# A change to a kernel

A Trainium2 kernel in raw Bass. Each change is traced through the code before it is run; then its result is given, and at the end why.

## The inputs

From the reference program:

~~~python
kernel_name = 'mk_hybrid_d1_jaxref_r8_098fc5'
~~~

The reference program's inputs, by name, type and shape:

~~~text
L0_attn_a_x: float32 [2, 1024, 128]
L0_attn_a_w_in: float32 [384, 128]
L0_attn_a_kernel_offsets: float32 [16, 16]
L0_attn_a_kernel_amplitudes: float32 [16, 16]
L0_attn_a_kernel_sharpness: float32 [16, 16]
L0_attn_b_W_in: float32 [128, 772]
L0_attn_b_conv_w: float32 [4, 512]
L0_attn_b_conv_b: float32 [512]
L0_attn_b_dt_bias: float32 [4]
L0_attn_b_A_log: float32 [4]
L0_attn_b_D: float32 [4]
L0_attn_b_norm_w: float32 [256]
L0_attn_b_W_out: float32 [256, 128]
L0_ffn_router_w: float32 [64, 128]
L0_ffn_correction_bias: float32 [64]
L0_ffn_up_w: float32 [64, 128, 64]
L0_ffn_down_w: float32 [64, 64, 128]
L0_ffn_shared_up_w: float32 [128, 256]
L0_ffn_shared_down_w: float32 [256, 128]
~~~

## The kernel

This version passes the check below. Parts that the changes do not touch are left out, as marked.

~~~python
import math
import struct
from contextlib import ExitStack
import concourse.bass as bass
from concourse import mybir
ALU = mybir.AluOpType
ACT = mybir.ActivationFunctionType
AX_X = mybir.AxisListType.X
F32 = mybir.dt.float32
BF16 = mybir.dt.bfloat16
F16 = mybir.dt.float16
F32R = mybir.dt.float32r
P = 128
D = 128
T = 2048
NT = T // P
BANK = 512
NQ = T // BANK
QT = BANK // P
LN_EPS = 1e-5
class Chain:
    def __init__(self, eng, sem, base=0):
        self.eng, self.sem, self.base, self.n = eng, sem, base, 0
# ... lines 24 to 27 left out
    def sync(self):
        self.eng.wait_ge(self.sem, self.base + self.n)
# ... lines 30 to 36 left out
    def sb(self, name, shape, dt=F32, ctx=None):
        return (ctx or self.ctx).enter_context(self.nc.sbuf_tensor(name, shape, dt))
# ... lines 39 to 50 left out
def allot_constants(m):
    m.ident = m.sb("ident", [P, P])
    m.identb = m.sb("identb", [P, P], BF16)
    m.flip_sum = m.sb("flip_sum", [P, 64], F16)
    m.pick = m.sb("pick", [P, 4, 9])
    m.upto = m.sb("upto", [P, P])
    m.after = m.sb("after", [P, P])
# ... lines 58 to 69 left out
def constants_turn(m, pool):
    nc = m.nc
    for t in (m.identb, m.flip_sum, m.pick):
# ... lines 73 to 76 left out
    pool_select(m, m.flip_sum[:], [[1, 64]], -63, ALU.not_equal, 1.0, 1).then_inc(m.turn_made, 1)
    pool.wait_ge(m.turn_made, 6)
    pool_select(m, m.flip_sum[:], [[1, 64]], -127, ALU.not_equal, 1.0, 1).then_inc(m.turn_made, 1)
# ... lines 80 to 86 left out
class LayerNorm:
    def __init__(self, m, tag, xn, xnT, bank):
        self.m, self.xn, self.xnT, self.bank = m, xn, xnT, bank
# ... lines 90 to 128 left out
    def tensor_quarter(self, pe, q):
# ... lines 130 to 132 left out
        for k in range(QT):
            last = self.m.nc.tensor.transpose(self.bank(q)[:, k * P:(k + 1) * P],
                                              self.xn[:, QT * q + k, :], self.m.ident[:])
        last.then_inc(self.turned, 1)
E_ALL = 64
# ... lines 138 to 149 left out
QH = NQ // HALVES
# ... lines 151 to 153 left out
HID_SLOTS = 4
# ... lines 155 to 164 left out
def weave(main, side):
    side = iter(side)
    due = next(side, None)
    for k, _ in enumerate(main):
        while due is not None and due <= k + 1:
            due = next(side, None)
    while due is not None:
# ... lines 172 to 196 left out
class Router:
# ... lines 198 to 201 left out
    def load(self, eng, router_w, correction_bias):
        eng.dma_start(self.rw[:], router_w).then_inc(self.rw_in, 16)
        eng.dma_start(self.cbias[:], correction_bias.rearrange("(a e) -> a e", a=1).broadcast_to([P, E_ALL])
                      ).then_inc(self.cbias_in, 16)
class FfnHead:
    def __init__(self, m, tag, b, tiles, router, xh, xl, c_rows, banks, plan, entry=None, spare=False):
# ... lines 208 to 211 left out
        self.before = None
# ... lines 213 to 220 left out
    def enter(self, eng, key):
        if key in self.entry:
            eng.wait_ge(*self.entry[key])
# ... lines 224 to 228 left out
    def tensor_program(self, pe):
        m, nc, t, at, router = self.m, self.m.nc, self.t, self.plan, self.router
        for j in range(QH):
            yield at.turn[j]
            pe.wait_ge(self.norm.norm, QT * (j + 1))
            self.enter(pe, "turn")
            for k in range(QT):
                last = nc.tensor.transpose(self.turn_bank[j][:, k * P:(k + 1) * P], t.xn[:, QT * j + k, :], m.ident[:])
            last.then_inc(self.turned, 1)
        for k in range(HT // 2):
            yield at.logits[k]
            if k == 0:
                pe.wait_ge(self.xnT_ready, QH)
                if self.before is None:
# ... lines 243 to 246 left out
            for tile in (2 * k, 2 * k + 1):
                last = nc.tensor.matmul(self.logit_bank[:, tile * E_ALL:(tile + 1) * E_ALL],
                                        t.xnT[:, tile * P:(tile + 1) * P], router.rwT[:], start=True, stop=True)
        last.then_inc(self.logits_ready, 1)
        yield at.newton + 8
        pe.wait_ge(self.rc_ready, 1)
        for k in range(QT):
            last = nc.tensor.transpose(self.c_bank[:, k * P:(k + 1) * P], t.rc[:, k, :, :].rearrange("p a e -> p (a e)"),
                                       m.ident[:])
        last.then_inc(self.rcT_done, 1)
    def scalar_program(self, a):
        nc, t, at = self.m.nc, self.t, self.plan
        yield at.var
        self.norm.scalar_root(a)
        yield at.score
# ... lines 262 to 270 left out
        yield at.root
        a.wait_ge(self.c_ready, 1)
        nc.scalar.activation(t.root, t.masked, ACT.Sqrt).then_inc(self.root_ready, 1)
    def pool_program(self, pool):
        if not self.spare:
            return
        nc, t, at = self.m.nc, self.t, self.plan
        for j in range(QH):
            yield at.turn[j]
            cols = slice(j * BANK, (j + 1) * BANK)
# ... lines 281 to 285 left out
    def vector_program(self, v):
        nc, t, at, router = self.m.nc, self.t, self.plan, self.router
        tt, ts = nc.vector.tensor_tensor, nc.vector.tensor_scalar
        yield at.var
        self.enter(v, "var")
        self.norm.vector_variance(v, 0)
        yield at.rows[0]
# ... lines 293 to 295 left out
        yield at.rows[1]
        self.norm.vector_rows(v, self.b * HT + QT, QT)
        for j in range(QH):
            cols = slice(j * BANK, (j + 1) * BANK)
            yield at.turn[j]
# ... lines 301 to 304 left out
            if not self.spare:
                yield at.turn[j] + 1
# ... lines 307 to 310 left out
        yield at.logits[0]
        if self.before is None:
# ... lines 313 to 316 left out
        place = at.route
        def more():
            nonlocal place
            place += at.every
# ... lines 321 to 323 left out
        if self.before is None:
# ... lines 325 to 386 left out
        place = at.newton
# ... lines 388 to 401 left out
        yield at.newton + 9
# ... lines 403 to 415 left out
def moe_ffn(m, tag, router_w, correction_bias, c_rows, first_done=False, out=None):
    nc = m.nc
    with ExitStack() as stage:
        m.stage = stage
        def sb(name, shape, dt=F32):
            return m.sb(f"{tag}_{name}", shape, dt, stage)
# ... lines 422 to 434 left out
        tiles = HeadTiles(sb, sb("xn", [P, HT, D])[:], sb("xnT", [D, TH])[:], [four[:, k, :, :] for k in range(4)])
# ... lines 436 to 464 left out
        def pe_units(pe):
            def up(unit):
                n, cols = unit.n, slice(unit.j * BANK, (unit.j + 1) * BANK)
# ... lines 468 to 471 left out
                for k, (w, x) in enumerate(((m.wu_h, xh[unit.b]), (m.wu_h, xl[unit.b]), (m.wu_l, xh[unit.b]))):
                    last = nc.tensor.matmul(hid[:, n % HID_SLOTS, :], w[:, unit.pp, :], x[:, cols],
                                            start=(k == 0), stop=(k == 2))
                last.then_inc(u.up_done, 1)
            def down(unit):
# ... lines 477 to 480 left out
                for k, (w, x) in enumerate(((m.wd_h, act_h), (m.wd_h, act_l), (m.wd_l, act_h))):
                    last = nc.tensor.matmul(acc[:, unit.j, :], w[:, unit.pp, :], x[:, s, :],
                                            start=(unit.pp == 0 and k == 0), stop=(unit.pp == NPAIRS - 1 and k == 2),
                                            skip_group_check=True)
                last.then_inc(u.down_done, 1)
# ... lines 486 to 493 left out
        def pe_tail(pe):
            for q in range(NQ):
                yield tail_place(q) + 4
                pe.wait_ge(u.outT_ready, q + 1)
                for k in range(QT):
                    last = nc.tensor.transpose(misc[:, q % QH, k * P:(k + 1) * P], outT[:, q % QH, k * P:(k + 1) * P],
                                               m.ident[:])
                last.then_inc(u.out_turned, 1)
# ... lines 502 to 530 left out
        def dve_units(v):
            for unit in map(Unit, range(ALL_UNITS)):
# ... lines 533 to 536 left out
                if k is None:
# ... lines 538 to 545 left out
        def dve_tail(v):
            for q in range(NQ):
# ... lines 548 to 551 left out
                if out is None:
# ... lines 553 to 555 left out
            if out is None:
                v.wait_ge(u.stats_taken, NT)
        def stage_program(head, units, tail, eng):
            def side():
                yield from head(heads[1], eng)
                yield from tail(eng)
            if heads[0]:
                run(head(heads[0], eng))
            weave(units(eng), side())
        with nc.Block() as block:
            @block.sync
            def _(sp):
# ... lines 568 to 574 left out
                if out is None:
# ... lines 576 to 591 left out
HD = D // HEADS
KERNELS = 16
BATCH = 2
L = T // BATCH
LT = L // P
G4 = 4
HEAD_GROUPS = HEADS // G4
ITERS = BATCH * HEAD_GROUPS
PIECES = 3
TERMS = ((0, 1), (0, 2), (0, 0), (1, 0), (2, 0), (1, 1))
QK_ROWS = len(TERMS) * HD
HALF = P // 2
MAX_W = 2 * L - P
COL_W = 2 * L - HALF
CHUNKS = 4
CW = COL_W // CHUNKS
STEPS = 2 * LT
ALL_STEPS = STEPS * ITERS
SLOTS = 3
OUT_COLS = G4 * (HD + 1)
# ... lines 612 to 615 left out
MAXIMA = G4 * LT // 2
# ... lines 617 to 621 left out
def step_columns(s, u):
    lh, mb = s // LT, LT - 1 - s % LT
    return lh * BANK - mb * P - u * HALF + L - HALF
class Pair:
    def __init__(self, n):
        self.n, self.phase, p = n, n // PHASE_PAIRS, n % PHASE_PAIRS
        self.it, self.lh = self.phase // 2, self.phase % 2
        self.b, self.g = self.it % BATCH, self.it // BATCH
        self.hp, self.lbq, self.mh = p // 8, p % 8 // 2, p % 2
        self.lb = self.lh * (LT // 2) + self.lbq
        self.last = p == PHASE_PAIRS - 1
def pairs_of_step(S):
    return [n for n in (AHEAD + 2 * S, AHEAD + 2 * S + 1) if n < PHASE_PAIRS * PHASES]
def phase_turned_in(S):
    return S // LT + 1 if S % LT == LT - 2 and S // LT + 1 < PHASES else None
def phase_out_in(S):
    return S // LT - 1 if S % LT == 2 and S >= LT else None
class Slots:
    def __init__(self):
# ... lines 641 to 645 left out
        for S in range(ALL_STEPS):
            pairs = pairs_of_step(S)
            if phase_out_in(S) is not None:
                self.take(("out", phase_out_in(S)), 1)
            for n in pairs[:1]:
                self.take(("pair", n), 2)
            if phase_turned_in(S) is not None:
                self.take(("maxima", phase_turned_in(S)), 1)
            for n in pairs[1:]:
# ... lines 655 to 657 left out
        self.out_bank = self.pairs_over % SLOTS
        self.others = [k for k in range(SLOTS) if k != self.out_bank]
# ... lines 660 to 663 left out
    def out(self, phase):
        at = self.start["out", phase]
        return (self.out_bank, at) if at >= self.pairs_over else (at % SLOTS, at + 1 - SLOTS)
class RowNorm:
    def __init__(self, m, tag, xn, t0, n, first=0):
        self.m, self.xn, self.tiles, self.first = m, xn, range(t0, t0 + n), first
        self.cut = slice(t0, t0 + n)
# ... lines 671 to 709 left out
def attention(m, x, w_in, offsets, amplitudes, sharpness, up_w, down_w, shared_up_w, shared_down_w,
              router_w, correction_bias, c_rows, early):
    nc = m.nc
    with ExitStack() as stage:
        before = ExitStack()
        m.stage = before
        def pre(name, shape, dt=F32):
            return m.sb(f"at_{name}", shape, dt, before)
        def sb(name, shape, dt=F32):
            return m.sb(f"at_{name}", shape, dt, stage)
        def sem(name):
            return m.sem(f"at_{name}")
        kd = nc.dram_tensor("k_parts", [HEADS, QK_ROWS, T], BF16).ap()
        qd = nc.dram_tensor("q_parts", [HEADS, QK_ROWS, T], BF16).ap()
        bias_d = nc.dram_tensor("bias_rows", [2, HEADS, 2 * L], F16).ap()
        bias_lo, bias_hi = (bias_d[k] for k in range(2))
        s1 = m.ps("at_rows", [P, SLOTS, BANK], ctx=stage)
        s2 = m.ps("at_cols", [P, 2, 2, BANK], ctx=stage)
        pv = m.ps("at_pv", [P, BANK], ctx=stage)
        xn, xnT = pre("xn", [P, NT, D]), pre("xnT", [D, T])
        wraw, wT = pre("wraw", [P, 3, D]), pre("wT", [D, 3, D])
        HG = HEADS * KERNELS // P
        off, amp, shp = pre("off", [P, HG]), pre("amp", [P, HG]), pre("shp", [P, HG])
        gau = pre("gau", [P, HG, 2 * L])
        ramp_i = gau[:, 0, :].bitcast(mybir.dt.int32)
        amp_mask, amp_of = pre("amp_mask", [P, HG, 2 * HEADS]), pre("amp_of", [P, HG, 2 * HEADS])
        b_hi, b_lo = pre("b_hi", [P, BANK], F16), pre("b_lo", [P, BANK], F16)
        parts = pre("parts", [P, BATCH, 2, PIECES, L], BF16)
        norms = [RowNorm(m, f"at{b}", xn, b * LT, LT) for b in range(BATCH)]
        before.close()
        allot_weights(m)
        m.x0 = [m.sb(f"x0_{k}", [D, TH], F32R, early) for k in ("high", "low")]
        m.stage = stage
        v_nat = sb("v_nat", [P, NT, D])
        q_st = sb("q_stack", [P, BATCH, 2, 2, BANK], BF16)
        k_st = sb("k_stack", [P, BATCH, 2, L], BF16)
        vst = sb("v_stack", [P, BATCH, LT, G4, 32])
        two_ones, warm = sb("two_ones", [32, P]), sb("warm", [P, 1])
        t_col = sb("table_cols", [P, G4, COL_W], F16)
        t_max = sb("table_max", [P, G4, MAX_W], F16)
        prob = sb("prob", [P, 2, G4, BANK])
        ramp = t_max[:].rearrange("p h n -> p (h n)")[:, 0:4 * L].bitcast(F32)
        rest, whole = prob[:, 0, :, :], prob[:, 1, :, :]
        raw = sb("raw_weights", [P, 2, 2, WCOLS])
        mx = sb("maxima", [P, MAXIMA, 2])
        mtop = sb("mtop", [P, 3, MAXIMA])
        negm = sb("negm", [P, 2, PIECES, HP_MAXIMA], BF16)
        negT = sb("negT", [PIECES * MAXIMA, P], BF16)
        oT = sb("oT", [P, BANK])
        rden = sb("rden", [P, QT, G4])
        onorm = sb("onorm", [P, QT, G4, HD])
        w_loaded, small_loaded = sem("w_loaded"), sem("small_loaded")
        x_in = [sem(f"x_in{q}") for q in range(NQ)]
        turned, xnT_ready = sem("turned"), sem("xnT_ready")
        w_turned, w_ready = sem("w_turned"), sem("w_ready")
        ramp_made, square_ready, gauss_ready = sem("ramp_made"), sem("square_ready"), sem("gauss_ready")
        mask_made, amp_ready, signs = sem("mask_made"), sem("amp_ready"), sem("signs_ready")
        bias_ready, b_hi_ready, b_lo_ready = sem("bias_ready"), sem("b_hi_ready"), sem("b_lo_ready")
        b_hi_out, b_lo_out = sem("b_hi_out"), sem("b_lo_out")
        proj_done, proj_read = sem("proj_done"), sem("proj_read")
        whole_ready, rest_ready = sem("whole_ready"), sem("rest_ready")
        high_first, high_ready = sem("high_first"), sem("high_ready")
        mid_ready, low_ready = sem("mid_ready"), sem("low_ready")
        stored = [sem("parts_out0"), sem("parts_out1")]
        v_done, v_copied = sem("v_done"), sem("v_copied")
        ones_made, ones_in = sem("ones_made"), sem("ones_in")
        vst_preset, v_ready = sem("vst_preset"), sem("v_ready")
        rest_out = sem("parts_out_rest")
        stack_in = [sem("stack_in_even"), sem("stack_in_odd")]
        max_tab_in = [sem(f"max_tab_in{hp}") for hp in range(2)]
        tab_in = [sem(f"tab_in{c}") for c in range(CHUNKS)]
        fills, slots_free = sem("slots_filled"), sem("slots_free")
        m_order, negm_ready = sem("m_order"), sem("negm_ready")
        max_in = [sem("max_in_low"), sem("max_in_high")]
        cols_ready, exp_done, pv_done = sem("cols_ready"), sem("exp_done"), sem("pv_done")
        oT_ready, o_order, x_added = sem("oT_ready"), sem("o_order"), sem("x_added")
        stats_taken = sem("stats_taken")
        raw_in = [sem("raw_in_even"), sem("raw_in_odd")]
        raw_high, raw_low = sem("raw_high"), sem("raw_low")
        slots = Slots()
        router = Router(m, sb, "at")
        tiles = HeadTiles(sb, v_nat[:, 0:HT, :], v_nat[:, HT:NT, :].rearrange("p t d -> p (t d)"),
                          [raw[:, i, j, :].rearrange("p (t e) -> p t e", e=E_ALL) for i in range(2) for j in range(2)])
        free = [s1[:, k, :] for k in slots.others]
        entry = {"var": (stats_taken, LT), "rows": (v_ready, ITERS), "turn": (slots_free, slots.pairs_over),
                 "score": (raw_low, 2 * len(WEIGHT_STEPS))}
        head = FfnHead(m, "f1", 0, tiles, router, m.x0[0][:], m.x0[1][:], c_rows, (free, free[1], free[0]),
                       AMONG_STEPS, entry, spare=True)
        KINDS = 2 * NQ
        STORES = 2 * PIECES
        FIRST_STACK = 16 * 6
        MORE_STACK = 16 * 8
        def stack_count(g):
            return FIRST_STACK + MORE_STACK * g
        def proj_bank(n):
            return s2[:, n % 4 // 2, n % 2, :]
        def v_bank(g):
            return pv[:] if g == 0 else proj_bank(g - 1)
        def part(n, piece):
            q = n // 2
            return parts[:, q // 2, n % 2, piece, q % 2 * BANK:(q % 2 + 1) * BANK]
        def takes(s, c):
            return step_columns(s, 1) < (c + 1) * CW and step_columns(s, 0) + BANK > c * CW
        chunk_ends = [max(s for s in range(STEPS) if takes(s, c)) for c in range(CHUNKS)]
        chunk_starts = [min(s for s in range(STEPS) if takes(s, c)) for c in range(CHUNKS)]
        def store_piece(eng, b, kind, piece, cut, out):
            at = [r for r, term in enumerate(TERMS) if term[1 - kind] == piece]
            step = at[1] - at[0] if len(at) > 1 else 1
            rows = (kd, qd)[kind][:, :, b * L:(b + 1) * L].rearrange("h (d r) l -> (h d) r l", d=HD)
            src = parts[cut, b, kind, piece, :].unsqueeze(1).broadcast_to([cut.stop - cut.start, len(at), L])
            eng.dma_start(rows[cut, at[0]:at[-1] + 1:step, :], src).then_inc(out, 16)
        def store_bias(eng, to, b_rows, out, c):
            eng.dma_start(to[:, c * BANK:(c + 1) * BANK], b_rows[32 * c:32 * c + HEADS, :]).then_inc(out, 16)
        def toeplitz(row, h0, nh, parts, c0, n):
            a = row[h0:h0 + nh, c0:c0 + n]
            return bass.AP(tensor=a.tensor, offset=a.offset, ap=[[1, parts], [2 * L, nh], [1, n]])
        def load_max_tables(eng, g, hp):
            for h in (2 * hp, 2 * hp + 1):
                eng.dma_start(t_max[:, h:h + 1, :],
                              toeplitz(bias_hi, G4 * g + h, 1, P, 0, MAX_W)).then_inc(max_tab_in[hp], 16)
        def load_table(eng, g, c):
            for r, row in ((0, bias_hi), (HALF, bias_lo)):
                eng.dma_start(t_col[r:r + HALF, :, c * CW:(c + 1) * CW],
                              toeplitz(row, G4 * g, G4, HALF, c * CW, CW)).then_inc(tab_in[c], 16)
        def load_q(eng, g, b, lh):
            for j in range(2):
                c0 = b * L + lh * BANK
                eng.dma_start(q_st[HALF * j:HALF * j + QK_ROWS, b, lh, :, :],
                              qd[G4 * g + j:G4 * g + G4:2, :, c0:c0 + BANK].rearrange("h r l -> r h l")
                              ).then_inc(stack_in[b], 16)
        def send_maxima(eng, phase, halves=(0, 1)):
            eng.wait_ge(slots_free, slots.end["maxima", phase])
            b, lh = phase // 2 % 2, phase % 2
            for j in halves:
                r = HALF * j + QK_ROWS
                n = PIECES * HP_MAXIMA
                eng.dma_start(q_st[r:r + PIECES, b, lh, :, :].rearrange("p h (t l) -> p (h t) l", l=P),
                              negT[j * n:(j + 1) * n, :]).then_inc(max_in[lh], 16)
        def load_k(eng, g, b, c0, n):
            for j in range(2):
                eng.dma_start(k_st[HALF * j:HALF * j + QK_ROWS, b, :, c0:c0 + n],
                              kd[G4 * g + j:G4 * g + G4:2, :, b * L + c0:b * L + c0 + n].rearrange("h r l -> r h l")
                              ).then_inc(stack_in[b], 16)
        def load_weights(eng, k):
            up, down = raw[:, k % 2, 0, :], raw[:, k % 2, 1, :]
            if k == 0:
                eng.dma_start(up[:, 0:SHARED * P], shared_up_w).then_inc(raw_in[0], 16)
                eng.dma_start(down[:, 0:SHARED * P].rearrange("p (s d) -> p s d", s=SHARED),
                              shared_down_w.rearrange("(s p) d -> p s d", p=P)).then_inc(raw_in[0], 16)
                return
            e = 2 * WPAIRS * (k - 1)
            eng.dma_start(up.rearrange("p (e i) -> p e i", i=HID),
                          up_w[e:e + 2 * WPAIRS].rearrange("e d i -> d e i")).then_inc(raw_in[k % 2], 16)
            eng.dma_start(down.rearrange("p (n d) -> p n d", d=D),
                          down_w[e:e + 2 * WPAIRS].rearrange("(n a) i d -> (a i) n d", a=2)).then_inc(raw_in[k % 2], 16)
        def weight_cut(k):
            return slice(0, SHARED) if k == 0 else slice(SHARED + WPAIRS * (k - 1), SHARED + WPAIRS * k)
        with nc.Block() as block:
            @block.sync
            def _(sp):
                rows = x.rearrange("b (q t p) d -> (b q) p t d", p=P, t=QT)
                for q in range(NQ):
                    sp.dma_start(m.x[:, QT * q:QT * (q + 1), :], rows[q]).then_inc(x_in[q], 16)
                pieces = list(enumerate((high_ready, mid_ready, low_ready)))
                sp.wait_ge(high_first, 2)
                for piece, ready in pieces:
                    sp.wait_ge(ready, 4 if piece else 2)
                    for kind in range(2):
                        store_piece(sp, 0, kind, piece, slice(0, G4 * HD), stored[0])
                    if piece == 0:
                        sp.wait_ge(b_hi_ready, 1)
                        for c in range(2, 4):
                            store_bias(sp, bias_hi, b_hi, b_hi_out, c)
                sp.wait_ge(stored[0], 16 * STORES)
                load_k(sp, 0, 0, 0, L)
                for lh in range(2):
                    load_q(sp, 0, 0, lh)
                router.load(sp, router_w, correction_bias)
                sp.wait_ge(b_lo_ready, 1)
                for c in range(4):
                    store_bias(sp, bias_lo, b_lo, b_lo_out, c)
                for piece, _ in pieces:
                    for kind in range(2):
                        store_piece(sp, 0, kind, piece, slice(G4 * HD, P), rest_out)
                sp.wait_ge(ones_made, 1)
                for j in range(2):
                    r = HALF * j + QK_ROWS
                    sp.dma_start(k_st[r:r + PIECES].rearrange("p b h l -> p (b h l)").bitcast(F32)
                                 .rearrange("p (n c) -> p n c", c=P),
                                 two_ones[0:PIECES, :].unsqueeze(1).broadcast_to([PIECES, BATCH * L // P, P])
# ... lines 900 to 902 left out
                for c in range(CHUNKS):
                    load_table(sp, 0, c)
                for piece, ready in pieces:
                    sp.wait_ge(ready, 8 if piece else 6)
                    for kind in range(2):
                        store_piece(sp, 1, kind, piece, slice(0, P), stored[1])
                send_maxima(sp, 0, (1,))
                sp.wait_ge(stored[1], 16 * STORES)
                load_k(sp, 0, 1, 0, L)
                for lh in range(2):
                    load_q(sp, 0, 1, lh)
                sp.wait_ge(rest_out, 16 * STORES)
                for S in range(ALL_STEPS):
                    it, s = S // STEPS, S % STEPS
                    b, g = it % BATCH, it // BATCH
                    more = g + 1 < HEAD_GROUPS
                    if phase_turned_in(S) is not None:
                        send_maxima(sp, phase_turned_in(S))
# ... lines 921 to 925 left out
                    if more:
                        for p in map(Pair, pairs_of_step(S)):
                            if p.b == 1 and p.lh == 1 and p.lbq == LT // 2 - 1 and p.mh == 1:
                                sp.wait_ge(slots_free, slots.end["pair", p.n])
                                load_max_tables(sp, g + 1, p.hp)
                        if b == 1 and s in chunk_ends:
                            sp.wait_ge(cols_ready, 2 * (S + 1))
                            for c in range(CHUNKS):
                                if chunk_ends[c] == s:
                                    load_table(sp, g + 1, c)
                        if s in (LT - 1, LT + 3, STEPS - 1):
                            sp.wait_ge(cols_ready, 2 * (S + 1))
# ... lines 938 to 945 left out
            def pool_program(pool):
                tt = nc.gpsimd.tensor_tensor
                nc.gpsimd.iota(ramp_i, [[1, 2 * L]], base=1 - L, channel_multiplier=0).then_inc(ramp_made, 1)
# ... lines 949 to 973 left out
                def take_v(it):
                    b, c0 = it % BATCH, it // BATCH * G4 * HD
                    nc.gpsimd.tensor_copy(
                        vst[:, b, :, :, 0:HD],
                        v_nat[:, b * LT:(b + 1) * LT, c0:c0 + G4 * HD].rearrange("p t (h d) -> p t h d", h=G4)
# ... lines 979 to 981 left out
                for it in range(BATCH):
                    take_v(it)
                constants_rest(m, pool)
                def split_weights(k):
# ... lines 986 to 991 left out
                    for a, (high, low) in enumerate(((m.wu_h, m.wu_l), (m.wd_h, m.wd_l))):
# ... lines 993 to 996 left out
                for S in range(ALL_STEPS):
                    if S % STEPS == 0 and S >= STEPS and S // STEPS + 1 < ITERS:
                        pool.wait_ge(pv_done, S)
                        take_v(S // STEPS + 1)
# ... lines 1001 to 1003 left out
            def tensor_program(pe):
                mm = nc.tensor.matmul
                pe.wait_ge(w_loaded, 16)
                pe.wait_ge(m.ident_made, 1)
                for a in range(3):
                    last = nc.tensor.transpose(pv[:, a * P:(a + 1) * P], wraw[:, a, :], m.ident[:])
                last.then_inc(w_turned, 1)
                def turn_rows(q):
                    pe.wait_ge(norms[q // 2].norm, QT * (q % 2 + 1))
                    for k in range(QT):
                        last = nc.tensor.transpose(s1[:, q % 2, k * P:(k + 1) * P], xn[:, QT * q + k, :], m.ident[:])
                    last.then_inc(turned, 1)
                def project(n):
                    pe.wait_ge(xnT_ready, n // 2 + 1)
                    mm(proj_bank(n), wT[:, (0, 2)[n % 2], :], xnT[:, n // 2 * BANK:(n // 2 + 1) * BANK],
                       start=True, stop=True).then_inc(proj_done, 1)
                turn_rows(0)
                turn_rows(1)
                pe.wait_ge(w_ready, 2)
                for n in range(KINDS // 2):
                    project(n)
                pe.wait_ge(amp_ready, 1)
                pe.wait_ge(gauss_ready, HG)
                for g in range(HG):
                    for c in range(4):
                        last = mm(s1[32 * c:32 * (c + 1), 2, :], amp_of[:, g, :], gau[:, g, c * BANK:(c + 1) * BANK],
                                  start=(g == 0), stop=(g == HG - 1))
                last.then_inc(bias_ready, 1)
                turn_rows(2)
                turn_rows(3)
                def second_batch():
                    for n in range(KINDS // 2, KINDS):
                        pe.wait_ge(proj_read, n - 3)
                        project(n)
                    yield
                    for g in range(NQ):
                        if g:
                            pe.wait_ge(high_ready, KINDS // 2 - 2 + g)
                        for k in range(QT):
                            t = g * QT + k
                            last = mm(v_bank(g)[:, k * P:(k + 1) * P], xnT[:, t * P:(t + 1) * P], wT[:, 1, :],
                                      start=True, stop=True)
                            if k % 2 == 1:
                                if k == QT - 1:
                                    last.then_inc(v_done, 1)
                                yield
                def rows_pair(n):
                    p, at = Pair(n), slots.start["pair", n]
                    if n % (2 * PHASE_PAIRS) == 0:
                        pe.wait_ge(stack_in[p.b], stack_count(p.g))
                    for j in range(2):
# ... lines 1055 to 1062 stand in the diff
                    pe.wait_ge(slots_free, at + 1 - SLOTS)
                    slot = s1[:, at % SLOTS, :].bitcast(BF16)
                    nc.tensor.transpose(slot[0:PIECES * MAXIMA, 0:P], negm[:].rearrange("p j a n -> p (j a n)"),
                                        m.identb[:]).then_inc(fills, 1)
                def turn_outputs(phase):
                    bank, freed = slots.out(phase)
                    pe.wait_ge(oT_ready, phase + 1)
                    pe.wait_ge(slots_free, freed)
                    for t in range(QT):
                        last = mm(s1[:, bank, t * OUT_COLS:(t + 1) * OUT_COLS], oT[:, t * P:(t + 1) * P],
                                  m.pick[:].rearrange("p h e -> p (h e)"), start=True, stop=True)
                    last.then_inc(fills, 1)
                def scores(S, hp):
                    it, s = S // STEPS, S % STEPS
                    b, lh, mb = it % BATCH, s // LT, LT - 1 - s % LT
                    if S > 0:
# ... lines 1079 to 1093 stand in the diff
                    if s == 0:
                        pe.wait_ge(v_ready, it + 1)
                    if s % LT == 0 and S > 0:
                        pe.wait_ge(oT_ready, S // LT)
                    for h in range(G4):
                        last = mm(pv[32 * h:32 * h + 32, :], vst[:, it % 2, LT - 1 - s % LT, h, :], prob[:, S % 2, h, :],
                                  start=(s % LT == 0), stop=(s % LT == LT - 1))
                    last.then_inc(pv_done, 1)
                pe.wait_ge(xnT_ready, NQ)
                pe.wait_ge(b_lo_ready, 1)
                more = second_batch()
                next(more)
                for n in range(AHEAD):
                    rows_pair(n)
                    if n:
                        next(more, None)
                    if n + 1 == TURN_FIRST_AFTER:
                        pe.wait_ge(m.turn_made, TURN_MADE)
                        turn_maxima(0)
                for _ in more:
                    pass
                pe.wait_ge(v_copied, NQ)
                pe.wait_ge(high_ready, KINDS - 2)
                pe.wait_ge(ones_in, 32)
                for S in range(ALL_STEPS):
                    it, s = S // STEPS, S % STEPS
                    pairs = pairs_of_step(S)
                    if phase_out_in(S) is not None:
                        turn_outputs(phase_out_in(S))
                    for n in pairs[:1]:
# ... lines 1124 to 1148 stand in the diff
                products(ALL_STEPS - 1)
                turn_outputs(PHASES - 1)
            def scalar_program(a):
                act = nc.scalar.activation
                for t, src in ((off, offsets), (shp, sharpness), (amp, amplitudes)):
                    a.dma_start(t[:], src.rearrange("(g h) k -> (h k) g", g=HG),
                                allow_slow_non_contiguous=True).then_inc(small_loaded, 16)
                a.dma_start(wraw[:], w_in.rearrange("(a e) d -> e a d", a=3)).then_inc(w_loaded, 16)
                def square(g):
                    act(gau[:, g, :], ramp[:], ACT.Square, bias=off[:, g:g + 1]).then_inc(square_ready, 1)
                def gaussian(g):
                    a.wait_ge(square_ready, g + 1)
                    act(gau[:, g, :], gau[:, g, :], ACT.Exp, scale=shp[:, g:g + 1]).then_inc(gauss_ready, 1)
                def high_part(n):
                    a.wait_ge(proj_done, n + 1)
                    nc.scalar.copy(part(n, 0), proj_bank(n)).then_inc(high_ready, 1)
                norms[0].scalar_root(a)
                a.wait_ge(signs, 3)
                square(0)
                a.wait_ge(w_turned, 1)
                nc.scalar.copy(wT[:, 0:2, :].rearrange("p a d -> p (a d)"), pv[:, 0:2 * D]).then_inc(w_ready, 1)
                nc.scalar.mul(wT[:, 2, :], pv[:, 2 * D:3 * D], 1.0 / math.sqrt(HD)).then_inc(w_ready, 1)
                square(1)
                for g in range(HG):
                    gaussian(g)
                    high_part(2 + g)
                a.wait_ge(bias_ready, 1)
                nc.scalar.copy(b_hi[:], s1[:, 2, :]).then_inc(b_hi_ready, 1)
                a.wait_ge(b_hi_ready, 1)
                for c in range(2):
                    store_bias(a, bias_hi, b_hi, b_hi_out, c)
                norms[1].scalar_root(a)
                a.wait_ge(b_hi_out, 64)
                for hp in range(2):
                    load_max_tables(a, 0, hp)
# ... lines 1184 to 1193 left out
                def take_outputs(phase):
                    a.wait_ge(pv_done, LT * (phase + 1))
                    if phase:
                        a.wait_ge(fills, slots.end["out", phase - 1])
                    nc.scalar.copy(oT[:], pv[:]).then_inc(oT_ready, 1)
                for S in range(ALL_STEPS):
                    if S % LT == 1 and S > 1:
                        take_outputs(S // LT - 1)
                    for hp in range(2):
                        a.wait_ge(cols_ready, 2 * S + hp + 1)
                        if S >= 2:
                            a.wait_ge(pv_done, S - 1)
                        act(prob[:, S % 2, 2 * hp:2 * hp + 2, :], s2[:, hp, :, :], ACT.Exp).then_inc(exp_done, 1)
                    yield
                take_outputs(PHASES - 1)
            def vector_program(v):
# ... lines 1210 to 1220 left out
                def rows_turned(q):
                    v.wait_ge(turned, q + 1)
                    nc.vector.tensor_copy(xnT[:, q * BANK:(q + 1) * BANK], s1[:, q % 2, :]).then_inc(xnT_ready, 1)
# ... lines 1224 to 1241 left out
                tt(b_lo[:], s1[:, 2, :], b_hi[:], ALU.subtract).then_inc(b_lo_ready, 1)
# ... lines 1243 to 1248 left out
                def pair_maxima(n):
                    p, at = Pair(n), slots.start["pair", n]
                    if p.b == 0 and p.lh == 0 and p.lbq == 0 and p.mh == 0:
                        v.wait_ge(max_tab_in[p.hp], 32 * (p.g + 1))
                    c = p.lb * P - p.mh * BANK + L - BANK
                    for j in range(2):
                        slot = s1[:, (at + j) % SLOTS, :]
                        v.wait_ge(fills, at + j + 1)
                        nc.vector.tensor_tensor_reduce(
                            out=slot, in0=slot, in1=t_max[:, 2 * p.hp + j, c:c + BANK][:, ::-1], scale=1.0,
                            scalar=-3.0e38, op0=ALU.add, op1=ALU.max,
                            accum_out=mx[:, j * HP_MAXIMA + p.hp * LT // 2 + p.lbq, p.mh:p.mh + 1]).then_inc(slots_free, 1)
                    if p.last:
                        negate_maxima(p.phase, slots.end["pair", n])
                def negate_maxima(phase, freed):
                    v.wait_ge(slots_free, freed)
                    def piece(k):
# ... lines 1266 to 1269 left out
                    ch.link(ts(piece(0), top(0), -1.0, None, ALU.mult))
                    ch.link(stt(out=top(1), in0=top(0), scalar=-1.0, in1=piece(0), op0=ALU.mult, op1=ALU.subtract))
                    ch.link(nc.vector.tensor_copy(piece(1), top(1)))
                    ch.link(tt(top(2), top(1), piece(1), ALU.subtract))
                    nc.vector.tensor_copy(piece(2), top(2)).then_inc(negm_ready, 1)
                def copy_maxima(phase):
                    v.wait_ge(fills, slots.end["maxima", phase])
                    if phase:
                        v.wait_ge(max_in[(phase - 1) % 2], 32 * ((phase - 1) // 2 + 1))
                    slot = s1[:, slots.start["maxima", phase] % SLOTS, :].bitcast(BF16)
                    nc.vector.tensor_copy(negT[:], slot[0:PIECES * MAXIMA, 0:P]).then_inc(slots_free, 1)
                def add_outputs(phase):
                    it, lh = phase // 2, phase % 2
                    c0, t0 = it // BATCH * G4 * HD, it % BATCH * LT + lh * QT
                    t4 = s1[:, slots.out(phase)[0], 0:QT * OUT_COLS].rearrange("p (t h e) -> p t h e", t=QT, h=G4)
                    v.wait_ge(fills, slots.end["out", phase])
# ... lines 1286 to 1289 left out
                    tt(onorm[:], t4[:, :, :, 0:HD], rden[:].unsqueeze(3).broadcast_to([P, QT, G4, HD]),
                       ALU.mult).then_inc(slots_free, 1)
                    v.wait_ge(slots_free, slots.end["out", phase])
                    rows = m.x[:, t0:t0 + QT, c0:c0 + G4 * HD]
                    tt(rows, rows, onorm[:].rearrange("p t h e -> p t (h e)"), ALU.add).then_inc(x_added, 1)
                    if it >= ITERS - BATCH:
# ... lines 1296 to 1302 left out
                for S in range(ALL_STEPS):
                    pairs = pairs_of_step(S)
                    if phase_out_in(S) is not None:
                        add_outputs(phase_out_in(S))
                    for n in pairs[:1]:
                        pair_maxima(n)
                    if phase_turned_in(S) is not None:
                        copy_maxima(phase_turned_in(S))
                    for n in pairs[1:]:
# ... lines 1312 to 1329 left out
SH = 4
# ... lines 1331 to 1338 left out
def mamba(m, W_in, conv_w, conv_b, dt_bias, A_log, Dskip, norm_w, W_out):
    nc = m.nc
    with ExitStack() as stage:
        m.stage = stage
        def sb(name, shape, dt=F32):
            return m.sb(f"ss_{name}", shape, dt, stage)
# ... lines 1345 to 1378 left out
        cols_turned, cols_ready = sem("cols_turned"), sem("cols_ready")
# ... lines 1380 to 1402 left out
        with nc.Block() as block:
# ... lines 1404 to 1417 left out
            def _(pe):
                mm = nc.tensor.matmul
# ... lines 1420 to 1426 left out
                for n in range(NU):
# ... lines 1428 to 1432 left out
                    mm(ps[:, 2 + n % 2, :], wx[:, blk, :], xnT[:, q * BANK:(q + 1) * BANK],
# ... lines 1434 to 1436 left out
                    mm(ps[:, 4 + n % 2, 0:ZD], xnT[:, n * P:(n + 1) * P], wzd[:],
                       start=True, stop=True).then_inc(zd_done, 1)
                pe.wait_ge(dec_ready, 1)
                for k, mask in enumerate((m.upto, m.after, m.ones)):
                    last = mm(ps[:, 6, k * NT * SH:(k + 1) * NT * SH], mask[:],
                              dec[:].rearrange("p t h -> p (t h)"), start=True, stop=True)
                last.then_inc(sums_done, 1)
                pe.wait_ge(expo_ready, 1)
                with pe.Fori(0, SEQ_CHUNKS) as i:
                    for b in range(SEQS):
# ... lines 1447 to 1449 left out
                        for k in range(3):
                            last = nc.tensor.transpose(ps[:, pb + 1, k * P:(k + 1) * P], xch[:, b, k, :], m.ident[:])
                        last.then_inc(tok_done, 1)
                        pe.wait_ge(H_ready, n + (b + 1))
                        mm(ps[:, pb + 2, 0:P], xch[:, b, 2, :], xch[:, b, 3, :], start=True, stop=True).then_inc(gt_done, 1)
                        pe.wait_ge(R_ready, n + (b + 1))
                        mm(ps[:, pb, :], m.after[:], R[:, b, :, :].rearrange("p h i -> p (h i)"),
                           start=True, stop=True).then_inc(seg_done, 1)
                    for b in range(SEQS):
# ... lines 1459 to 1461 left out
                        mm(ps[:, pb + 2, P:P + INNER], xch[:, b, 3, :], H[:, b, :, :].rearrange("p h c -> p (h c)"),
# ... lines 1463 to 1465 left out
                        for h in range(SH):
                            a = h // 2
                            last = mm(ps[:, pb + 3, h * P:(h + 1) * P], M[:, b, h, :],
                                      dtx[:, b, 2 * a:2 * a + 2, :].rearrange("p h c -> p (h c)"), start=True, stop=True)
                        last.then_inc(intra_done, 1)
                        pe.wait_ge(wxx_ready, n + (b + 1))
                        pe.wait_ge(btok_ready, n + (b + 1))
                        mm(ps[:, pb, 0:INNER], btok[:, b, :], wxx[:, b, :, :].rearrange("p h c -> p (h c)"),
# ... lines 1474 to 1477 left out
                for g in range(NT // 2 + 1):
                    if g < NT // 2:
                        if g >= 2:
                            pe.wait_ge(yT_ready, g - 1)
                        for j in range(2):
                            for c in range(2):
                                last = nc.tensor.transpose(ps[:, g % 2, (2 * j + c) * P:(2 * j + c + 1) * P],
                                                           yg[:, 2 * g + j, c * P:(c + 1) * P], m.ident[:])
                        last.then_inc(yT_done, 1)
                    if g >= 1:
# ... lines 1488 to 1491 left out
                        for j in range(2):
                            for c in range(2):
                                last = mm(ps[:, 2 + f % 2, j * P:(j + 1) * P], ygT[:, f % 2, j, c, :], wout[:, c, :],
                                          start=(c == 0), stop=(c == 1))
                        last.then_inc(out_done, 1)
            @block.scalar
            def _(a):
# ... lines 1499 to 1503 left out
                nc.scalar.copy(cols[:], ps[:, 7, 0:NV]).then_inc(cols_ready, 1)
                for q in range(2, NQ):
                    ln.scalar_quarter(a, q)
                a.wait_ge(cols_ready, 1)
                a.wait_ge(padded, 1)
                for n in range(NU):
                    q, blk = n // CB, n % CB
                    s, c0 = q // 2, (q % 2) * BANK
                    a.wait_ge(conv_done, n + 1)
                    act(xc[:, blk, s, c0:c0 + BANK], ps[:, 2 + n % 2, :], ACT.Identity,
                        bias=cbias[:, blk:blk + 1], scale=tap[:, CONV - 1, blk:blk + 1]).then_inc(raw_ready, 1)
                    if s:
                        a.wait_ge(conv_ready, n - 2 * CB + 1 if c0 else CB * (SEQ // BANK - 1) + blk + 1)
                    nc.scalar.copy(raw[:, blk, CONV - 1 + c0:CONV - 1 + c0 + BANK],
# ... lines 1518 to 1528 left out
                for n in range(NU):
                    q, blk = n // CB, n % CB
                    s, c0 = q // 2, (q % 2) * BANK
                    a.wait_ge(conv_ready, n + 1)
                    act(xc[:, blk, s, c0:c0 + BANK], xc[:, blk, s, c0:c0 + BANK], ACT.Silu).then_inc(silu_ready, 1)
# ... lines 1534 to 1538 left out
                def square(i, b):
                    n = SEQS * i
                    t = bass.ds(i + b * SEQ_CHUNKS, 1)
# ... lines 1542 to 1545 left out
                def body(i, first=False, final=False):
# ... lines 1547 to 1550 left out
                    for b in range(SEQS):
                        if not final:
                            a.wait_ge(inter_done, n + (b + 1))
                            nc.scalar.copy(xch[:, b, :, :], xc[:, :, b, bass.ds(P * i + P, P)]).then_inc(chunk_ready, 1)
# ... lines 1555 to 1573 left out
            def _(pool):
# ... lines 1575 to 1617 left out
                for b in range(SEQS):
                    make_R(b, slice(b * SEQ_CHUNKS, b * SEQ_CHUNKS + 1))
                def body(i, more):
                    n = SEQS * i
                    for b in range(SEQS):
                        t = bass.ds(i + b * SEQ_CHUNKS, 1)
# ... lines 1624 to 1627 left out
                        if more:
                            pool.wait_ge(seg_done, n + (b + 1))
                            make_R(b, bass.ds(i + (b * SEQ_CHUNKS + 1), 1))
                    for b in range(SEQS):
                        t = bass.ds(i + b * SEQ_CHUNKS, 1)
# ... lines 1633 to 1643 left out
            def _(v):
# ... lines 1645 to 1647 left out
                v.wait_ge(cols_ready, 1)
                for n in range(NU):
                    q, blk = n // CB, n % CB
                    s, c0 = q // 2, (q % 2) * BANK
                    v.wait_ge(raw_ready, n + 1)
                    v.wait_ge(conv_read, n + 1)
                    out = xc[:, blk, s, c0:c0 + BANK]
                    for k in range(CONV - 1):
                        ins = stt(out=out, in0=raw[:, blk, c0 + k:c0 + k + BANK], scalar=tap[:, k, blk:blk + 1],
# ... lines 1657 to 1670 left out
                with v.Fori(0, SEQ_CHUNKS) as i:
# ... lines 1672 to 1674 left out
                    for b in range(SEQS):
                        t = bass.ds(i + b * SEQ_CHUNKS, 1)
# ... lines 1677 to 1694 left out
                    for b in range(SEQS):
                        t = bass.ds(i + b * SEQ_CHUNKS, 1)
# ... lines 1697 to 1752 left out
def kernel(**inputs):
# ... lines 1754 to 1763 left out
    for i, (shape, dtype) in enumerate(_OUTS):
# ... lines 1765 to 1769 left out
~~~

## The check

Each version is built for the chip and then run in the instruction-level simulator with its race detector on. The run must end, and the outputs must be finite and agree with the reference within bounds. A version can fail by a data race, a semaphore race, a deadlock, NaN or inf, wrong values, a read of memory that it has not written, or a refusal by the build. The simulator fills memory that was never written with NaN and refuses most reads of bytes that still belong to an earlier tile.

## Change 1, to the kernel above

~~~diff
--- before.py
+++ after.py
@@ -1055,8 +1055,12 @@
                         r = slice(HALF * j, HALF * j + QK_ROWS)
                         if at + j >= SLOTS:
                             pe.wait_ge(slots_free, at + j + 1 - SLOTS)
-                        mm(s1[:, (at + j) % SLOTS, :], q_st[r, p.b, p.lh, p.hp, p.lbq * P:(p.lbq + 1) * P],
-                           k_st[r, p.b, p.hp, p.mh * BANK:(p.mh + 1) * BANK], start=True, stop=True).then_inc(fills, 1)
+                        for c in range(2):
+                            q0 = p.lbq * P + c * HALF
+                            last = mm(s1[c * HALF:(c + 1) * HALF, (at + j) % SLOTS, :],
+                                      q_st[r, p.b, p.lh, p.hp, q0:q0 + HALF],
+                                      k_st[r, p.b, p.hp, p.mh * BANK:(p.mh + 1) * BANK], start=True, stop=True)
+                        last.then_inc(fills, 1)
                 def turn_maxima(phase):
                     at = slots.start["maxima", phase]
                     pe.wait_ge(negm_ready, phase + 1)
@@ -1079,15 +1083,20 @@
                         pe.wait_ge(exp_done, 2 * (S - 1) + hp + 1)
                     for j in range(2):
                         r = slice(HALF * j, HALF * j + QK_ROWS + PIECES)
-                        mm(s2[:, hp, j, :], k_st[r, b, hp, mb * P:(mb + 1) * P],
-                           q_st[r, b, lh, hp, :], start=True, stop=False)
-                def biases(S, hp):
-                    for j in range(2):
+                        for u in range(2):
+                            k0 = mb * P + u * HALF
+                            mm(s2[u * HALF:(u + 1) * HALF, hp, j, :], k_st[r, b, hp, k0:k0 + HALF],
+                               q_st[r, b, lh, hp, :], start=True, stop=False)
+                def biases(S, hp, second):
+                    for r in range(2):
+                        j = 1 - r if second else r
+                        half = slice(HALF * r, HALF * (r + 1))
                         for u in range(2):
                             c = step_columns(S % STEPS, u)
-                            last = mm(s2[u * HALF:(u + 1) * HALF, hp, j, :], m.flip_sum[:],
-                                      t_col[:, 2 * hp + j, c:c + BANK], start=False, stop=True)
-                    last.then_inc(cols_ready, 1)
+                            last = mm(s2[u * HALF:(u + 1) * HALF, hp, j, :], m.flip_sum[half, :],
+                                      t_col[half, 2 * hp + j, c:c + BANK], start=False, stop=second)
+                    if second:
+                        last.then_inc(cols_ready, 1)
                 def products(S):
                     it, s = S // STEPS, S % STEPS
                     pe.wait_ge(exp_done, 2 * S + 2)
@@ -1124,25 +1133,24 @@
                         rows_pair(n)
                     if s % LT == 0:
                         pe.wait_ge(max_in[s // LT], 32 * (it + 1))
+                    if it % BATCH == 0:
+                        for c in range(CHUNKS):
+                            if chunk_starts[c] == s:
+                                pe.wait_ge(tab_in[c], 32 * (it // BATCH + 1))
+                    scores(S, 0)
+                    biases(S, 0, False)
+                    scores(S, 1)
+                    if phase_turned_in(S) is not None:
+                        turn_maxima(phase_turned_in(S))
                     if pairs:
-                        for hp in range(2):
-                            scores(S, hp)
-                        if phase_turned_in(S) is not None:
-                            turn_maxima(phase_turned_in(S))
-                        if it % BATCH == 0:
-                            for c in range(CHUNKS):
-                                if chunk_starts[c] == s:
-                                    pe.wait_ge(tab_in[c], 32 * (it // BATCH + 1))
-                        for hp in range(2):
-                            biases(S, hp)
+                        biases(S, 0, True)
+                        biases(S, 1, False)
                         for n in pairs[1:]:
                             rows_pair(n)
                     else:
-                        for hp in range(2):
-                            scores(S, hp)
-                            biases(S, hp)
-                            if hp == 0 and phase_turned_in(S) is not None:
-                                turn_maxima(phase_turned_in(S))
+                        biases(S, 1, False)
+                        biases(S, 0, True)
+                    biases(S, 1, True)
                     if S > 0:
                         products(S - 1)
                     yield
~~~

### Trace

1. The hunks, in order.
- `rows_pair`: each matmul into `s1[:, (at + j) % SLOTS, :]` becomes two of 64 output partitions; `fills` moves to the second.
- `scores`: each matmul into `s2[:, hp, j, :]` becomes two of 64 partitions, each `start=True`.
- `biases` gains `second`. The contraction over `m.flip_sum` and `t_col` is split into row halves `r` = 0, 1; `j` is `r` in the first call and `1 - r` in the second; `cols_ready` is incremented only in the second call.
- Main loop: the `tab_in` waits move ahead of `scores(S, 0)` and out of `if pairs:`; the calls are reordered.

2. `rows_pair` indices. `q0 = p.lbq * P + c * HALF`; `lbq` runs 0 to 3, so the first slice is 0:64 and the last 448:512, inside the 512 columns of `q_st`. Stationary column `q0 + i` lands on partition `c * 64 + i`, which equals the old mapping. `start=True` clears bits over the bank and the quadrants written: `c = 0` clears quadrants 0-1, `c = 1` quadrants 2-3, and each overwrites all 512 columns. Both halves use the same rows `r` and differ in column tile. The Trainium skill ("TensorE: Matmul & The Clock Gate") states that matmuls start and end in program order, so `last.then_inc(fills, 1)` covers the first half. `fills` still counts one per `j`. The two `j` use different rows and different slots, `at % 3` and `(at + 1) % 3`.

3. `scores` indices. `k0 = mb * P + u * HALF`; at `s = 0`, `mb = 7`, giving 896:960 and 960:1024, inside `L` = 1024; at `s = 15`, `mb = 0`, giving 0:64 and 64:128. `s2` is `[P, 2, 2, BANK]`, four banks `(hp, j)`. The two `start=True` matmuls of a bank write disjoint quadrants, so neither clears the other's bits. All 128 partitions and 512 columns have the bit set afterwards.

4. Row range in `scores`. `r` spans `QK_ROWS + PIECES` rows from `HALF * j`. `OUT_COLS = G4 * (HD + 1)` against `pick` of `[P, 4, 9]` gives `HD` = 8, so 48 + 3 = 51 rows: 0:51 for `j = 0`, 64:115 for `j = 1`. Call these row tiles R0 and R1. `scores` writes bank `(hp, 0)` from R0 and bank `(hp, 1)` from R1.

5. Does the bias sum stay the same? First call: `r = 0` goes to `j = 0`, `r = 1` to `j = 1`. Second call: `r = 0` goes to `j = 1`, `r = 1` to `j = 0`. Each bank gets both halves once, with `t_col[half, 2 * hp + j, ...]` for its own head. `load_table` writes `bias_hi` to rows 0:64 and `bias_lo` to rows 64:128, so the two halves add up to the old 128-row contraction. All use `start=False`; no `start=True` falls on the bank in between, since `scores(S, 1)` targets the `hp = 1` banks and `turn_maxima` and `rows_pair` target `s1`. Both operands start at partition `64 * r`, the output at 0 or 64, all legal tile positions. The arithmetic holds up to fp32 rounding.

6. New hazard: one bank is now written from two row tiles of one tiling mode. Before the change the bias matmuls spanned all 128 rows, overlapping the rows of `scores`. Now bank `(hp, 0)` gets R0 (scores), R0 (first call), then R1 (second call); bank `(hp, 1)` gets R1, R1, then R0. The Trainium skill ("PSUM — Partial Sum Buffer") states that different row tiles may not access one bank at the same time, that software must synchronise them, and that such writes to one bank and quadrant raise a collision or give wrong sums. Program order of start and end does not prevent overlap, because row tiles run concurrently. Is the change of row tile on a bank ordered?

7. The sequence with `pairs` non-empty, written as bank/row tile, two matmuls each:
- `scores(S,0)`: (0,0)/R0, (0,1)/R1
- `biases(S,0,False)`: (0,0)/R0, (0,1)/R1
- `scores(S,1)`: (1,0)/R0, (1,1)/R1
- `biases(S,0,True)`: (0,1)/R0, (0,0)/R1
- `biases(S,1,False)`: (1,0)/R0, (1,1)/R1
- `rows_pair`: `s1`/R0, `s1`/R1
- `biases(S,1,True)`: (1,1)/R0, (1,0)/R1

No two adjacent matmuls hit one bank from different row tiles. For (0,1): the R1 write, then `scores(S,1)`, then the R0 write. For (1,1): the R1 write, then `rows_pair`, then the R0 write. In the `else:` branch, (1,1)/R1 is followed by (0,1)/R0 and (0,0)/R1, then (1,1)/R0.

8. What separates them is other matmuls only. The earlier bias matmuls carry no increment of their own (`if second:` guards `cols_ready`). The waits in between, `exp_done` in `scores`, `slots_free` in `rows_pair` and, on the steps where it runs, `negm_ready` and `slots_free` in `turn_maxima`, are raised by ScalarE and VectorE. `exp_done >= 2 * (S - 1) + 2` concerns step `S - 1` and says nothing of this step's first call. At `S = 0` the `if S > 0:` guard skips it.

9. Does the spacing itself close it? Take (0,1) at `S = 0`. X = (0,1)/R1, `u = 0`, and Y = (0,1)/R0, `u = 0`, share quadrants 0-1. Between them stand (1,1)/R1 with `u` = 0 and 1, which use the same row and column tile of the array as X and its partner. Y starts after those start. If a matmul on the same array tile can begin only once the earlier one has streamed through, X is done feeding before Y starts. The same pattern holds for (0,0), (1,0) and (1,1) in both branches; with exactly one pair and no `pairs[1:]` it would fail, but `pairs_of_step` gives two consecutive `n`, and one alone only if `AHEAD` is odd, a line left out. The Trainium skill ("TensorE: Matmul & The Clock Gate") also states that one matmul's drain overlaps the next one's fill, and that the same-tile start comes 512 columns later. With two such matmuls between, X's drain of about 128 cycles can end only if both column tiles serialise; they do not, as `u = 0` and `u = 1` run side by side. Y may therefore start a few nanoseconds after the separator starts, while X still drains into bank (0,1). The spacing narrows the overlap and does not rule it out.

10. `tab_in`. The wait now precedes `scores(S, 0)` and no longer depends on `pairs`. `load_table` adds 32 per group and chunk, so `32 * (g + 1)` is reached: group 0 in the prologue, group `g + 1` after `cols_ready >= 2 * (S + 1)` at `chunk_ends[c]` of `b == 1`, an earlier step. No cycle arises.

11. `cols_ready` rises twice per step, `hp = 0` then `hp = 1`, matching `2 * S + hp + 1`. All reads of `t_col` in step `S` precede the second increment. `rows_pair` now stands before it and waits on `slots_free` from VectorE, which needs `fills` issued earlier, not this step's `cols_ready`.

12. Weighing. Indices, sums and semaphore counts hold. The open item is steps 6 to 9: from `S = 0` on, each `s2` bank takes accumulating writes from R0 and R1 with no semaphore between them, only intervening matmuls. The forecast is a PSUM bank conflict, first on bank `s2[:, 0, 1, :]`. A pass remains if the separating same-tile matmuls count as ordering.

Verdict before the run: it fails with a data race (chance of passing: 42 in 100).

### Result

The version failed with a data race.

~~~text
PsumBankConflict: PSUM bank conflict (core 0): PE WRITE(at_cols) and the earlier PE WRITE(at_cols) both use PSUM bank 4, partitions 0-31, and nothing orders them: the earlier instruction is PE instruction #151 and engine PE is only synchronized with PE instructions through #138. PSUM collision: two Tensor Engine matmuls from different row tiles (stationary operands at SBUF partitions 64 and 0, tiling mode 64x64) write the same PSUM bank quadrant (partitions 0-63 and 0-63) without ordering. The PE array runs different row tiles of one tiling mode concurrently; on trn2 this is NRT error 1004 (PSUM_COLLISION) at 4 or more fp32 columns per matmul and silently wrong sums at 1-2 columns.
Prior Instruction I-542 :  PE Matmult out=[dt.float32@at_cols_set+512:[[2048, 64], [1, 512]]] in=[dt.float16@at_table_cols_set+509952:[[7936, 64], [1, 512]], dt.float16@flip_sum_set+4096:[[64, 64], [1, 64]]] start_tensor_calc=False stop_tensor_calc=False tile_size=(64, 64) tile_position=(64, 0) 
Current Instruction I-548 :  PE Matmult out=[dt.float32@at_cols_set+512:[[2048, 64], [1, 512]]] in=[dt.float16@at_table_cols_set+2048:[[7936, 64], [1, 512]], dt.float16@flip_sum_set:[[64, 64], [1, 64]]] start_tensor_calc=False stop_tensor_calc=True tile_size=(64, 64) tile_position=(0, 0) 
~~~

## Trying a fix

Steps 6 to 9 found this: bank 4 is `s2[:, 0, 1, :]`; I-542 (#151, row tile 64) is the first `biases` call, I-548 (row tile 0) the second. One repair is a completion count from each first call, awaited before its second, for both `hp`.

~~~diff
--- before.py
+++ after.py
@@ -783,4 +783,5 @@
         max_in = [sem("max_in_low"), sem("max_in_high")]
         cols_ready, exp_done, pv_done = sem("cols_ready"), sem("exp_done"), sem("pv_done")
+        halves_done = sem("halves_done")
         oT_ready, o_order, x_added = sem("oT_ready"), sem("o_order"), sem("x_added")
         stats_taken = sem("stats_taken")
@@ -1089,4 +1090,6 @@
                                q_st[r, b, lh, hp, :], start=True, stop=False)
                 def biases(S, hp, second):
+                    if second:
+                        pe.wait_ge(halves_done, 2 * S + hp + 1)
                     for r in range(2):
                         j = 1 - r if second else r
@@ -1096,6 +1099,5 @@
                             last = mm(s2[u * HALF:(u + 1) * HALF, hp, j, :], m.flip_sum[half, :],
                                       t_col[half, 2 * hp + j, c:c + BANK], start=False, stop=second)
-                    if second:
-                        last.then_inc(cols_ready, 1)
+                    last.then_inc(cols_ready if second else halves_done, 1)
                 def products(S):
                     it, s = S // STEPS, S % STEPS
~~~

Both branches make the first calls in the order `hp` 0, 1, so `2 * S + hp + 1` counts the right one, and matmuls complete in order. The next step's `scores` is ordered through `cols_ready` and `exp_done`. Every awaited increment is issued earlier on the same queue, so no deadlock arises. One more semaphore, and a later fault hidden by the early stop, remain as smaller risks. Chance of passing: 86 in 100.

The patched version passed the check.

The run confirms that a counted wait between the first and second `biases` calls satisfies the check, and that the new semaphore fits; the patched version was not run on a chip. The patch cures the fault: the increment sits on the last matmul of the first call, which matmuls before it precede in completion. It gives up the overlap of the two calls of one `hp`, and matmuls queued behind the wait are held with it; the split and the call order stay.

## Why change 1 failed

The rule comes from the message and from the Trainium skill ("PSUM — Partial Sum Buffer"): different row tiles may not write one bank quadrant at the same time unless software synchronises them. In the original kernel each bias matmul took all 128 rows of `m.flip_sum[:]`, so no bias matmul was in the tiling mode of the `scores` matmuls, which took rows of one 64-row half.

On a chip an overlap gives status 1004; whether five intervening matmuls still leave an overlap there was not run.

The trace in hindsight. Steps 6 and 8 decided it: bank `(hp, 1)` "gets R1, R1, then R0", with no semaphore between. Step 9 named the reported pair, X and Y on (0,1) at `S = 0`.

Five matmuls stand between X and Y: X's `u = 1` partner, two into (1,0)/R0 and two into (1,1)/R1; step 9 weighs only the last two. Its words "can end only if both column tiles serialise" are too strong, since any other delay of Y past X's drain would do as well; its conclusion, that the spacing does not rule the overlap out, does not need them.

The result settles step 12's doubt for the checker: intervening matmuls do not count as ordering. The trace named no second fault, and the patched version showed none; its pass bears out steps 5, 10 and 11 on sums, waits and counts.

To carry over. When matmuls on part of the rows, such as 64-row halves, write PSUM, list for each bank quadrant the start partitions of the stationary operands that write it. If a bank quadrant receives two row tiles of one tiling mode, look for an explicit drain or a semaphore wait, direct or through another engine, that can pass only once the earlier write has completed; matmuls placed in between are neither.
